# A change to a kernel

A Trainium2 kernel in raw Bass. Each change is traced through the code before it is run; then its result is given, and at the end why.

## The inputs

The reference program's inputs, by name, type and shape:

~~~text
x: float32 [2, 256, 64, 64]
L0_conv_gn_weight: float32 [256]
L0_conv_gn_bias: float32 [256]
L0_conv_qkv_weight: float32 [768, 256]
L0_conv_qkv_bias: float32 [768]
L0_conv_proj_weight: float32 [256, 256]
L0_conv_proj_bias: float32 [256]
L1_conv_gamma0: float32 [256]
L1_conv_beta0: float32 [256]
L1_conv_w0: float32 [256, 256, 3, 3]
L1_conv_gamma1: float32 [256]
L1_conv_beta1: float32 [256]
L1_conv_w1: float32 [256, 256, 3, 3]
~~~

## The kernel

This version passes the check below. Parts that the changes do not touch are left out, as marked.

~~~python
from contextlib import ExitStack
import numpy as np
import concourse.bass as bass
from concourse import mybir
ALU = mybir.AluOpType
ACT = mybir.ActivationFunctionType
F32 = mybir.dt.float32
F16 = mybir.dt.float16
AX = mybir.AxisListType
RMAX = bass.bass_isa.ReduceOp.max
P = 128
B, C, H, W = 2, 256, 64, 64
CB = C // P
HEADS = 4
HD = C // HEADS
GROUPS = 32
N = H * W
TB = 512
NB = N // TB
KT = N // P
QT = TB // P
UNITS = 2 * QT * NB
PBUF = 4
TAPS = 9
PW = W + 2
CR = 2 * TB // W
CT = CR * W
BLOCKS = H // CR
EPS = 1e-5
GN_EPS = BN_EPS = EPS
SHIFT = 32768.0
RANGE = 4096.0
GN_MAX = float(np.sqrt(C // GROUPS * N))
BN_MAX = float(np.sqrt(B * N))
GW, GB, QKVB, PB, BN0, BN1 = 0, 2, 4, 10, 12, 16
NPAR = 20
IDENT, GAVG, MASK = 0, P, 2 * P
NCONST = 2 * P + TB
POOL_TILES = {False: [kt for kt in range(KT) if kt % 4 != 3], True: [0, 1] + list(range(6, KT - 4, 3))}
DVE_TILES = {last: [kt for kt in range(KT) if kt not in POOL_TILES[last]] for last in (False, True)}
DVE_ADDS = {last: len(DVE_TILES[last]) for last in (False, True)}
POOL_ADDS = {last: len(POOL_TILES[last]) - 1 for last in (False, True)}
SPLITS = 4
THREE = [kt for kt in range(15) if kt % 4 in (1, 2)]
def units_of(kt):
    first = 2 * kt + sum(t < kt for t in THREE)
    if kt in THREE:
        return [first], [first + 1], [first + 2]
    return ([first], [], [first + 1]) if first < UNITS else ([], [], [])
PER_BATCH = 2 * (NB - 2) + NB
NORM_PARTS = {kt: n for n, kt in enumerate((15, 17, 18, 19, 21, 22, 23, 25))}
NP = len(NORM_PARTS)
def adds_until(kt, last):
    if kt in DVE_TILES[last]:
        return DVE_TILES[last].index(kt) + 1
    return max(POOL_TILES[last].index(kt), 1)
def adds_before(adds, pair, qb):
    return pair * ((NB - 1) * adds[False] + adds[True]) + qb * adds[False]
class Shared:
    pass
def build(nc, x, qkv_t, proj_t, w0_t, w1_t, par_d, const_d, out):
    x1_d = nc.dram_tensor("x1_scratch", (B, CB, P, N), F32, kind="Internal").ap()
    with ExitStack() as top:
        def sem(name):
            return top.enter_context(nc.semaphore(name))
        def sb(stack, name, shape, dt=F32):
            return stack.enter_context(nc.sbuf_tensor(name, shape, dt))
        ps = top.enter_context(nc.psum_tensor("ps", [P, 8, TB], F32))
# ... lines 69 to 80 left out
        gn_a = sb(top, "gn_a", [P, B * CB])
        gn_b = sb(top, "gn_b", [P, B * CB])
# ... lines 83 to 88 left out
        xt = sb(top, "xt", [P, 2, CB, TB])
        x_used = sem("x_used")
        x_in = [sem("x_in0"), sem("x_in1")]
        y_out = [sem("y_out0"), sem("y_out1")]
        pv_done = sem("pv_done")
        proj_ready = sem("proj_ready")
# ... lines 95 to 100 left out
        g.proj_w, g.ones, g.gn_a, g.gn_b, g.bound, g.fscale = proj_w, ones, gn_a, gn_b, bound, fscale
        g.exp_scale, g.qk_bias, g.proj_bias, g.bn_st, g.xt = exp_scale, qk_bias, proj_bias, bn_st, xt
        g.x_used, g.x_in, g.pv_done, g.proj_ready = x_used, x_in, pv_done, proj_ready
# ... lines 104 to 110 left out
            g.xn = sb(first, "xn", [P, 2, CB, TB])
# ... lines 112 to 115 left out
def sign_weights(nc, act, g, signs, layer, c):
    act.wait_ge(g.wf_in, 16 * (c + (layer * CB + 1)))
    nc.scalar.activation(signs[:, bass.ds(c, 1)].rearrange("p c t o -> p (c t o)"), g.wf[:],
                         ACT.Sign).then_inc(g.sign_done, 1)
    act.wait_ge(g.sign_done, c + (layer * CB + 1))
    nc.scalar.activation(g.wf[:], g.wf[:], ACT.Abs,
                         accum_out=g.wsum[:, layer, bass.ds(c, 1)]).then_inc(g.wsum_ready, 1)
def prologue(nc, x, qkv_t, proj_t, w0_t, par_d, const_d, g):
    par, const, ones = g.par, g.const, g.ones
    with ExitStack() as ctx:
        def sem(name):
            return ctx.enter_context(nc.semaphore(name))
        def sb(name, shape, dt=F32):
            return ctx.enter_context(nc.sbuf_tensor(name, shape, dt))
# ... lines 130 to 155 left out
        def _(sp):
            for i in range(B * CB):
                sp.dma_start(xf[:, i, :], x[i // CB, i % CB]).then_inc(xf_in[i], 16)
            for s in range(2):
                sp.dma_start(g.xn[:, s], x[0, :, :, s * TB:(s + 1) * TB].rearrange("c p n -> p c n")).then_inc(
                    g.xn_in[s], 16)
            sp.dma_start(g.wst[:].rearrange("p c j o -> p (c j o)"), qkv_t[0]).then_inc(g.w_staged, 16)
            sp.dma_start(g.wf[:], w0_t[0]).then_inc(g.wf_in, 16)
        @block.scalar
        def _(act):
            act.dma_start(wq[:].rearrange("p h c j o -> p h (c j o)"),
                          qkv_t.rearrange("h p n -> p h n")).then_inc(wq_in, 16)
            act.dma_start(par[:], par_d).then_inc(par_in, 16)
            act.dma_start(g.proj_w[:], proj_t.rearrange("c p o -> p c o")).then_inc(proj_in, 16)
            act.dma_start(const[:], const_d).then_inc(const_in, 16)
            act.wait_ge(wq_in, 16)
            nc.scalar.activation(wq_abs[:], wq[:], ACT.Abs).then_inc(wq_abs_ready, 1)
            act.wait_ge(var_ready, 1)
            nc.scalar.activation(std[:], var[:], ACT.Sqrt).then_inc(std_ready, 1)
# ... lines 175 to 189 left out
        def _(pe):
# ... lines 191 to 206 left out
            mm(g.ps[:, 1, 0:2 * B * CB], const[:, GAVG:GAVG + P], mv[:].rearrange("p a b -> p (a b)"),
               start=True, stop=True).then_inc(gmean_mm, 1)
            pe.wait_ge(dev_ready, 1)
            mm(g.ps[:, 2, 0:B * CB], const[:, GAVG:GAVG + P], dev[:], start=True, stop=True).then_inc(gdev_mm, 1)
            pe.sem_inc(g.pv_done, 1)
            pe.sem_inc(g.proj_ready, 4)
        @block.vector
        def _(dve):
            steps = [0]
            def step(ins):
                steps[0] += 1
                ins.then_inc(small, 1)
                dve.wait_ge(small, steps[0])
# ... lines 220 to 222 left out
            v.scalar_tensor_tensor(out=xnb[:], in0=apar[:, GW:GW + 2], scalar=GN_MAX, in1=apar[:, GB:GB + 2],
                                   op0=ALU.mult, op1=ALU.add).then_inc(xnb_ready, 1)
            bn = apar[:, BN0:BN0 + 8].rearrange("p (l k c) -> p l k c", l=2, k=2)
            step(v.scalar_tensor_tensor(out=cbound[:], in0=bn[:, :, 0, :], scalar=BN_MAX, in1=bn[:, :, 1, :],
                                        op0=ALU.mult, op1=ALU.add))
            def stats(i):
                dve.wait_ge(xf_in[i], 16)
                for n in range(NB):
                    last = v.bn_stats(gn_st[:, i, n, :], xf[:, i, n * TB:(n + 1) * TB])
                step(last)
                return v.bn_aggr(mv[:, i, :], gn_st[:, i].rearrange("p n s -> p (n s)"))
# ... lines 234 to 239 left out
            step(v.tensor_reduce(loc[:, 0:2], qkb[:].rearrange("p (j h) -> p j h", j=2), AX.X, ALU.max))
            v.tensor_reduce(loc[:, 2:4], cbound[:], AX.X, ALU.max).then_inc(loc_ready, 1)
            dve.wait_ge(gmean_mm, 1)
            step(v.tensor_copy(mvg[:].rearrange("p a b -> p (a b)"), g.ps[:, 1, 0:2 * B * CB]))
            step(v.tensor_tensor(tmp[:], mv[:, :, 0], mvg[:, :, 0], ALU.subtract))
            v.tensor_tensor(dev[:], tmp[:], tmp[:], ALU.mult).then_inc(dev_ready, 1)
            dve.wait_ge(bound_ready, 1)
            step(v.tensor_scalar(g.bound[:], g.bound[:], 1e-6, None, ALU.max))
# ... lines 248 to 254 left out
            v.scalar_tensor_tensor(out=var[:], in0=g.ps[:, 2, 0:B * CB], scalar=GN_EPS, in1=mvg[:, :, 1],
                                   op0=ALU.add, op1=ALU.add).then_inc(var_ready, 1)
            dve.wait_ge(std_ready, 1)
            step(v.reciprocal(var[:], std[:]))
# ... lines 259 to 264 left out
def attention(nc, x, qkv_t, w0_t, x1_d, g):
    xt, y32, wst, x1t = g.xt, g.y32, g.wst, g.y_tile
    k2, q2, own, other, xn = g.k2, g.q2, g.own, g.other, g.xn
    ident = g.const[:, IDENT:IDENT + P]
    mask = g.const[0:QT, MASK:MASK + TB].rearrange("p (a n) -> p a n", a=QT)
    with ExitStack() as ctx:
        def sem(name):
            return ctx.enter_context(nc.semaphore(name))
        def sb(name, shape, dt=F32):
            return ctx.enter_context(nc.sbuf_tensor(name, shape, dt))
# ... lines 275 to 282 left out
        rec = sb("rec", [P, TB])
        o_all = sb("o_all", [P, CB, N])
        pair_bias = sb("pair_bias", [P, 2])
        pair_gn = sb("pair_gn", [P, 2, CB])
        m_part = sb("m_part", [P, UNITS])
        m_max = sb("m_max", [P, 2 * QT])
        m_neg = sb("m_neg", [P, 2 * QT])
        ps_v = [g.ps_o, g.ps_misc]
        xn_ready = sem("xn_ready")
        y_ready = sem("y_ready")
        hi_ready = sem("hi_ready")
        split_done = sem("split_done")
        qlo_done = sem("qlo_done")
        v_copied = sem("v_copied")
        s_ready = sem("s_ready")
        exp_done = sem("exp_done")
        dve_add, pool_add = sem("dve_add"), sem("pool_add")
        tot_ready = sem("tot_ready")
        sum_ready = sem("sum_ready")
# ... lines 302 to 314 left out
        def cols(i, n=TB):
            return bass.ds(i * n, n)
        @block.sync
        def _(sp):
            def load(src, b, n, s, used):
                sp.wait_ge(g.x_used, used)
                sp.dma_start(xt[:, s], src[b, :, :, cols(n)].rearrange("c p n -> p c n")).then_inc(g.x_in[s], 16)
            def store(b, n, s):
                sp.wait_ge(x1_ready, (b * NB + n + 3) * CB)
                sp.dma_start(x1_d[b, :, :, cols(n)].rearrange("c p n -> p c n"), x1t[:, s]).then_inc(g.y_out[s], 16)
            for b in range(B):
                before = b * PER_BATCH
                for hp in range(2):
# ... lines 328 to 331 left out
                    if pair < B * 2 - 1:
                        sp.wait_ge(g.proj_ready, 4 + (pair + 1) * (3 * NB))
                        sp.dma_start(wst[:].rearrange("p c j o -> p (c j o)"),
                                     qkv_t[1 - hp]).then_inc(g.w_staged, 16)
# ... lines 336 to 345 left out
                if b < B - 1:
                    sp.wait_ge(g.wsum_ready, b + 1)
                    sp.dma_start(g.wf[:], w0_t[b + 1]).then_inc(g.wf_in, 16)
                for s in range(2):
                    store(b, NB - 2 + s, s)
        @block.gpsimd
        def _(pool):
            def split(b, hp, n2, s):
                pn = (b * 2 + hp) * NB + n2 * 2 + s
                pool.wait_ge(g.pv_done, 1 + (b * 2 + hp) * (NB * KT))
                pool.wait_ge(hi_ready, pn * 2 + 1)
                for h in range(2):
                    nc.gpsimd.tensor_tensor(q2[h][own[h], cols(n2 * 2 + s)], y32[own[h], s, 0],
                                            q1[h][own[h], cols(n2 * 2 + s)], ALU.subtract).then_inc(qlo_done, 1)
            def sums(pair, qb, first, last):
                it = pair * NB + qb
                tiles, base = POOL_TILES[last], adds_before(POOL_ADDS, pair, qb)
                for n in range(1, POOL_ADDS[last] + 1):
                    pool.wait_ge(exp_done, it * KT + (tiles[n] + 1))
                    if n > 1:
                        pool.wait_ge(pool_add, base + (n - 1))
                    elif first:
                        pool.wait_ge(sum_ready, it + 1)
                    else:
                        pool.wait_ge(tot_ready, pair * (NB - 1) + qb + 1)
                    a = prob[:, tiles[0] % PBUF] if n == 1 else acc_pool[:]
                    nc.gpsimd.tensor_tensor(acc_pool[:], a, prob[:, tiles[n] % PBUF], ALU.add).then_inc(pool_add, 1)
                if not last:
                    pool.wait_ge(pool_add, base + POOL_ADDS[last])
                    pool.wait_ge(dve_add, adds_before(DVE_ADDS, pair, qb) + DVE_ADDS[last])
                    nc.gpsimd.tensor_tensor(tot[:], acc_pool[:], acc_dve[:], ALU.add).then_inc(tot_ready, 1)
            pool.sem_inc(tot_ready, 1)
            pool.sem_inc(sum_ready, 1)
            pool.sem_inc(qlo_done, 4)
            with pool.Fori(0, B) as b:
                with pool.Fori(0, 2) as hp:
                    with pool.Fori(0, NB // 2) as n2:
                        for s in range(2):
                            split(b, hp, n2, s)
                    pair = b * 2 + hp
                    sums(pair, 0, True, False)
                    with pool.Fori(1, NB - 1) as qb:
                        sums(pair, qb, False, False)
                    sums(pair, NB - 1, False, True)
        @block.scalar
        def _(act):
            def project(b, hp, n2, s):
                pn = (b * 2 + hp) * NB + n2 * 2 + s
                for j, dst in enumerate((q1, k1)):
                    act.wait_ge(g.proj_ready, 4 + pn * 3 + j + 1)
                    if j:
                        act.wait_ge(split_done, SPLITS * (pn + 1))
                    else:
                        act.wait_ge(qlo_done, 2 + 2 * pn)
                    nc.scalar.activation(y32[:, s, j], g.ps_s[:, s, j], ACT.Identity,
                                         bias=pair_bias[:, j:j + 1],
                                         scale=g.fscale[:, j:j + 1]).then_inc(y_ready, 1)
                    act.wait_ge(y_ready, 4 + pn * 2 + (j + 1))
                    for h in range(2):
                        last = nc.scalar.activation(dst[h][own[h], cols(n2 * 2 + s)], y32[own[h], s, j], ACT.Copy)
                    if j:
                        for h in range(2):
                            last = nc.scalar.activation(k2[h][own[h], cols(n2 * 2 + s)], y32[own[h], s, j], ACT.Copy)
                    last.then_inc(hi_ready, 1)
            def softmax(pair, qb, first, last=False):
                it = pair * NB + qb
                for kt in range(KT):
# ... lines 413 to 422 left out
                if not first:
                    act.wait_ge(norm_done, it * NP)
                nc.scalar.activation(o_raw[:], g.ps_o, ACT.Copy).then_inc(o_copied, 1)
            act.sem_inc(split_done, 2 * SPLITS)
            act.sem_inc(y_ready, 4)
            with act.Fori(0, B) as b:
                with act.Fori(0, 2) as hp:
# ... lines 430 to 436 left out
                    for s in range(2):
                        act.wait_ge(g.xn_in[s], 16 * (b * 2 + hp + 1))
                        for c in range(CB):
                            nc.scalar.activation(xn[:, s, c], xn[:, s, c], ACT.Identity, bias=pair_gn[:, 1, c:c + 1],
                                                 scale=pair_gn[:, 0, c:c + 1]).then_inc(xn_ready, 1)
                    act.wait_ge(g.pv_done, 1 + it0 * KT)
                    with act.Fori(0, NB // 2) as n2:
# ... lines 444 to 451 left out
        def _(pe):
            mm = nc.tensor.matmul
            def project(b, hp, n2, s, maxima):
                it0 = (b * 2 + hp) * NB
                pn = it0 + n2 * 2 + s
                pe.wait_ge(g.w_staged, 16 * (b * 2 + hp + 1))
                pe.wait_ge(xn_ready, (pn + 1) * CB)
                pe.wait_ge(y_ready, 2 + pn * 2)
                if not maxima:
                    pe.wait_ge(x1_ready, (b * NB + 1 + s) * CB)
                for j in range(2):
                    for c in range(CB):
                        last = mm(g.ps_s[:, s, j], wst[:, c, j, :], xn[:, s, c, :], start=(c == 0), stop=(c == CB - 1))
                    last.then_inc(g.proj_ready, 1)
                    if maxima:
                        first_maxima(it0, n2 - 1, s, [2 * j, 2 * j + 1])
                pe.wait_ge(v_copied, 1 + pn)
                if not maxima:
                    pe.wait_ge(norm_done if s else o_copied, it0 * NP if s else it0)
                for t in range(QT):
                    for c in range(CB):
                        last = mm(ps_v[s][:, t * P:(t + 1) * P], xn[:, s, c, t * P:(t + 1) * P], wst[:, c, 2, :],
                                  start=(c == 0), stop=(c == CB - 1))
                    if maxima and t == 1:
                        first_maxima(it0, n2 - 1, s, [4, 5])
                last.then_inc(g.proj_ready, 1)
                if maxima:
                    first_maxima(it0, n2 - 1, s, [6, 7])
            def first_maxima(it, n2, s, units):
                if units[0] == 0:
                    pe.wait_ge(split_done, SPLITS * (it + n2 * 2 + s + 3))
                for n in units:
                    h, t = n // QT, n % QT
                    pe.wait_ge(mx_used, 1 + it * UNITS + (n2 * 2 + s) * (2 * QT) + n)
                    mm(g.ps_max[:, n % 2], q1[h][:, t * P:(t + 1) * P], k1[h][:, cols(n2 * 2 + s)],
                       start=True, stop=True).then_inc(mx_ready, 1)
            def next_maxima(it, qb, units):
                for u in units:
                    h, t, kb = u // (QT * NB), u // NB % QT, u % NB
                    pe.wait_ge(mx_used, 1 + it * UNITS + u)
                    mm(g.ps_max[:, u % 2], q1[h][:, bass.ds(qb * TB + t * P, P)], k1[h][:, kb * TB:(kb + 1) * TB],
                       start=True, stop=True).then_inc(mx_ready, 1)
            def max_rows(it):
                pe.wait_ge(m_neg_ready, it + 1)
                for h in range(2):
                    last = mm(g.ps_misc[0:QT, h * P:(h + 1) * P], m_neg[:, h * QT:(h + 1) * QT], ident,
                              start=True, stop=True)
                last.then_inc(m_rows, 1)
            def column_sums(pair, qb, last):
                if last:
                    pe.wait_ge(pool_add, adds_before(POOL_ADDS, pair, qb) + POOL_ADDS[True])
                    pe.wait_ge(dve_add, adds_before(DVE_ADDS, pair, qb) + DVE_ADDS[True])
                else:
                    pe.wait_ge(tot_ready, pair * (NB - 1) + qb + 2)
                parts = [acc_pool, acc_dve] if last else [tot]
                for part in parts:
                    for h in range(2):
                        ins = mm(g.ps_misc[own[h], :], g.ones[:, 0:HD], part[:, h * TB:(h + 1) * TB],
                                 start=(part is parts[0]), stop=(part is parts[-1]))
                ins.then_inc(sum_ready, 1)
            def values(it, kt, first):
                pe.wait_ge(exp_done, it * KT + (kt + 1))
                if kt == 0 and not first:
                    pe.wait_ge(o_copied, it)
                for h in range(2):
                    last = mm(g.ps_o[own[h], :], vals[:, kt, own[h]], prob[:, kt % PBUF, h * TB:(h + 1) * TB],
                              start=(kt == 0), stop=(kt == KT - 1))
                last.then_inc(g.pv_done, 1)
# ... lines 520 to 544 left out
            def output_projection(b, n2, s, later):
                pe.wait_ge(norm_done, b * (2 * NB * NP) + (2 * NB - later) * NP)
                pe.wait_ge(x1_ready, (b * NB + n2 * 2 + s + 1) * CB)
                for m in range(CB):
                    for c in range(CB):
                        last = mm(g.ps_s[:, s, m], g.proj_w[:, c, m * P:(m + 1) * P],
                                  o_all[:, c, cols(n2 * 2 + s)], start=(c == 0), stop=(c == CB - 1))
                last.then_inc(out_ready, 1)
            with pe.Fori(0, B) as b:
                with pe.Fori(0, 2) as hp:
# ... lines 555 to 561 left out
                    for s in range(2):
                        first_maxima(it0, NB // 2 - 1, s, range(2 * QT))
                    pe.wait_ge(qlo_done, 4 + 2 * (it0 + NB))
                    pe.wait_ge(v_copied, 2 + it0 + NB)
                    max_rows(it0)
# ... lines 567 to 577 left out
        @block.vector
        def _(dve):
            v = nc.vector
            dve.sem_inc(v_copied, 2)
            dve.sem_inc(mx_used, 2)
            dve.sem_inc(x1_ready, 2 * CB)
            dve.sem_inc(x1_used, 2 * CB)
            for s in range(2):
                dve.sem_inc(g.y_out[s], 16)
            def project(b, hp, n2, s):
                pn = (b * 2 + hp) * NB + n2 * 2 + s
                dve.wait_ge(g.x_in[s], b * (8 * PER_BATCH) + hp * (8 * (NB - 2)) + n2 * 16)
                dve.wait_ge(g.proj_ready, 1 + pn * 3)
                for c in range(CB):
                    i = bass.ds(b * CB + c, 1)
                    v.tensor_scalar(xn[:, s, c], xt[:, s, c], g.gn_a[:, i], g.gn_b[:, i],
                                    ALU.mult, ALU.add).then_inc(xn_ready, 1)
                dve.wait_ge(xn_ready, (pn + 1) * CB)
                dve.sem_inc(g.x_used, 1)
            def split_q(b, hp, n2, s):
                pn = (b * 2 + hp) * NB + n2 * 2 + s
                here = cols(n2 * 2 + s)
                dve.wait_ge(g.pv_done, 1 + (b * 2 + hp) * (NB * KT))
                dve.wait_ge(hi_ready, pn * 2 + 1)
                for h in range(2):
                    v.tensor_copy(q1[h][other[h], here], q1[h][own[h], here]).then_inc(split_done, 1)
            def split_k(b, hp, n2, s):
                pn = (b * 2 + hp) * NB + n2 * 2 + s
                here = cols(n2 * 2 + s)
                dve.wait_ge(hi_ready, pn * 2 + 2)
                for h in range(2):
                    v.tensor_tensor(k1[h][other[h], here], y32[own[h], s, 1], k1[h][own[h], here],
                                    ALU.subtract).then_inc(split_done, 1)
            def copy_v(b, hp, n2, s):
                pn = (b * 2 + hp) * NB + n2 * 2 + s
                dve.wait_ge(g.proj_ready, 4 + (pn + 1) * 3)
                v.tensor_copy(vals[:, bass.ds((n2 * 2 + s) * QT, QT), :],
                              ps_v[s].rearrange("p (t d) -> p t d", t=QT)).then_inc(v_copied, 1)
            def first_maxima(it, n2, s, units):
                for n in units:
                    dve.wait_ge(mx_ready, it * UNITS + (n2 * 2 + s) * (2 * QT) + (n + 1))
                    v.tensor_reduce(m_part[:, bass.ds(n2 * 2 + (n * NB + s), 1)], g.ps_max[:, n % 2], AX.X,
                                    ALU.max).then_inc(mx_used, 1)
            def project_step(b, hp, n2, s, last=False):
                it0 = (b * 2 + hp) * NB
                before, after = (n2 - 1 + s, 1 - s), (n2 + s, 1 - s)
                if not last:
                    project(b, hp, *after)
                first_maxima(it0, n2 - 1, s, [0, 1])
                split_q(b, hp, *before)
                first_maxima(it0, n2 - 1, s, [2, 3])
                split_k(b, hp, *before)
                first_maxima(it0, n2 - 1, s, [4, 5])
                copy_v(b, hp, *before)
                first_maxima(it0, n2 - 1, s, [6, 7])
            def next_maxima(it, units):
                for u in units:
                    dve.wait_ge(mx_ready, it * UNITS + (u + 1))
                    v.tensor_reduce(m_part[:, u:u + 1], g.ps_max[:, u % 2], AX.X, ALU.max).then_inc(mx_used, 1)
            def negate_max(it):
                dve.wait_ge(mx_used, 2 + it * UNITS + UNITS)
                v.tensor_reduce(m_max[:], m_part[:].rearrange("p (t k) -> p t k", k=NB), AX.X,
                                ALU.max).then_inc(m_max_done, 1)
                dve.wait_ge(m_max_done, it + 1)
                v.tensor_scalar(m_neg[:], m_max[:], -1.0 / SHIFT, None, ALU.mult).then_inc(m_neg_ready, 1)
            def write_max_rows(it, qb):
                dve.wait_ge(m_rows, it + 1)
                for h in range(2):
                    s0 = other[h].start
                    v.tensor_tensor(q2[h][s0:s0 + QT, cols(qb)].rearrange("p (a n) -> p a n", a=QT),
                                    g.ps_misc[0:QT, h * P:(h + 1) * P].unsqueeze(1).to_broadcast([QT, QT, P]),
                                    mask, ALU.mult).then_inc(q2_ready, 1)
            def normalize(it, hp, qb, part, parts):
                size = TB // parts
                c = slice(part * size, (part + 1) * size)
                if part == 0:
                    dve.wait_ge(sum_ready, it + 2)
                    dve.wait_ge(o_copied, it + 1)
                v.reciprocal(rec[:, c], g.ps_misc[:, c]).then_inc(rec_done, NP // parts)
                dve.wait_ge(rec_done, it * NP + (part + 1) * (NP // parts))
                v.tensor_tensor(o_all[:, bass.ds(hp, 1), bass.ds(qb * TB + part * size, size)].rearrange(
                    "p a n -> p (a n)"), o_raw[:, c], rec[:, c], ALU.mult).then_inc(norm_done, NP // parts)
            def query_block(it, pair, hp, qb, first, with_max):
                adds, tiles, base = 0, DVE_TILES[not with_max], adds_before(DVE_ADDS, pair, qb)
                for kt in range(KT + 1):
# ... lines 663 to 665 left out
                    if kt - 1 in tiles:
                        dve.wait_ge(exp_done, it * KT + kt)
                        tile = prob[:, (kt - 1) % PBUF]
                        if adds:
                            dve.wait_ge(dve_add, base + adds)
                            v.tensor_tensor(acc_dve[:], acc_dve[:], tile, ALU.add).then_inc(dve_add, 1)
                        else:
                            dve.wait_ge(sum_ready if first else tot_ready,
                                        it + 1 if first else pair * (NB - 1) + qb + 1)
                            v.tensor_copy(acc_dve[:], tile).then_inc(dve_add, 1)
# ... lines 676 to 682 left out
            def residual(b, n2, s):
                nn = b * NB + n2 * 2 + s
                dve.wait_ge(out_ready, nn + 1)
                dve.wait_ge(g.x_in[s], b * (8 * PER_BATCH) + 16 * (NB - 2) + (n2 + 1) * 16)
                dve.wait_ge(g.y_out[s], 16 * (b * (NB // 2) + n2 + 1))
                dve.wait_ge(x1_used, (nn + 1) * CB)
                for m in range(CB):
                    v.scalar_tensor_tensor(out=x1t[:, s, m], in0=g.ps_s[:, s, m],
                                           scalar=g.proj_bias[:, m:m + 1], in1=xt[:, s, m],
                                           op0=ALU.add, op1=ALU.add).then_inc(x1_ready, 1)
                dve.wait_ge(x1_ready, (nn + 3) * CB)
                dve.sem_inc(g.x_used, 1)
            def statistics(b, n2, s):
                nn = b * NB + n2 * 2 + s
                for m in range(CB):
                    v.bn_stats(g.bn_st[:, m, bass.ds(nn, 1), :].rearrange("p a s -> p (a s)"),
                               x1t[:, s, m]).then_inc(x1_used, 1)
            with dve.Fori(0, B) as b:
                with dve.Fori(0, 2) as hp:
                    pair = b * 2 + hp
                    it0 = pair * NB
                    split_q(b, hp, 0, 0)
                    split_k(b, hp, 0, 0)
                    copy_v(b, hp, 0, 0)
                    dve.wait_ge(xn_ready, (it0 + 2) * CB)
                    project(b, hp, 1, 0)
                    with dve.Fori(1, NB // 2 - 1) as n2:
                        for s in range(2):
                            project_step(b, hp, n2, s)
                    project_step(b, hp, NB // 2 - 1, 0)
                    project_step(b, hp, NB // 2 - 1, 1, True)
                    split_q(b, hp, NB // 2 - 1, 1)
                    split_k(b, hp, NB // 2 - 1, 1)
                    copy_v(b, hp, NB // 2 - 1, 1)
                    for s in range(2):
                        first_maxima(it0, NB // 2 - 1, s, range(2 * QT))
                    negate_max(it0)
                    write_max_rows(it0, 0)
                    query_block(it0, pair, hp, 0, True, True)
                    with dve.Fori(1, NB - 1) as qb:
# ... lines 723 to 734 left out
def convolutions(nc, x1_d, w1_t, out, g):
    with ExitStack() as ctx:
        def sem(name):
            return ctx.enter_context(nc.semaphore(name))
        def sb(name, shape, dt=F32):
            return ctx.enter_context(nc.sbuf_tensor(name, shape, dt))
        rows = sb("rows", [P, 2, CB, CR + 2, W])
        comb = sb("comb", [P, CB, 4, CR // 2, W])
        parts = sb("parts", [P, 2, CB, 2, 4, CR // 2, PW], F16)
# ... lines 744 to 755 left out
        bn_a = sb("bn_a", [P, 2, CB])
        bn_b = sb("bn_b", [P, 2, CB])
        signs = (g.signs0, signs1)
        res = [t[:].rearrange("p a c n -> p (a c n)").rearrange("p (m n) -> p m n", m=CB) for t in (g.xt, g.y_tile)]
        border = sem("border")
        small = sem("bn_small")
        bvar_ready, bstd_ready, bn_ready = sem("bvar_ready"), sem("bstd_ready"), sem("bn_ready")
        wsum_mm, scale_ready = sem("wsum_mm"), sem("scale_ready")
        wmid_step = sem("wmid_step")
        rows_in = [sem("rows_in0"), sem("rows_in1")]
        relu_done = sem("relu_done")
        zero_rows = sem("zero_rows")
        comb_done = sem("comb_done")
        hi_done, lo_done = sem("hi_done"), sem("lo_done")
        conv_ready = sem("conv_ready")
        half_done = sem("half_done")
        mid_done = sem("mid_done")
        conv_evac = sem("conv_evac")
        stats_done = sem("stats_done")
# ... lines 775 to 777 left out
        def where(k):
            b, q = k // BLOCKS % B, k % BLOCKS
            return b, q, max(q * CR - 1, 0), min((q + 1) * CR + 1, H)
        def slot_rows(k):
            b, q, first, end = where(k)
            return slice(first - (q * CR - 1), end - (q * CR - 1))
        @block.sync
        def _(sp):
            def load_rows(k):
                b, q, first, end = where(k)
                if k >= 2:
                    sp.wait_ge(comb_done, (k - 1) * CB)
                sp.dma_start(rows[:, k % 2, :, slot_rows(k), :].rearrange("p c r w -> p c (r w)"),
                             x1_d[b, :, :, first * W:end * W].rearrange("c p n -> p c n")).then_inc(rows_in[k % 2], 16)
            def load_weights(c):
                sp.wait_ge(g.wsum_ready, CB + c)
                sp.dma_start(g.wf[:], w1_t[c]).then_inc(g.wf_in, 16)
            def load_residual(k):
                b, q, _, _ = where(k)
                sp.dma_start(res[k % 2], x1_d[b, :, :, q * CT:(q + 1) * CT].rearrange("c p n -> p c n")).then_inc(
                    res_in[k % 2], 16)
            for b in range(B):
                for s in range(2):
                    sp.wait_ge(g.y_out[s], 16 + 16 * (b + 1) * NB // 2)
                for q in range(BLOCKS):
                    load_rows(b * BLOCKS + q)
# ... lines 804 to 807 left out
            for k in range(B * BLOCKS):
                b, q, _, _ = where(k)
                sp.wait_ge(res_done, (k + 1) * CB)
                sp.dma_start(out[b, :, :, q * CT:(q + 1) * CT].rearrange("c p n -> p c n"), res[k % 2]).then_inc(
                    res_out[k % 2], 16)
                if k + 2 < B * BLOCKS:
                    sp.wait_ge(res_out[k % 2], 16 * (k // 2 + 1))
                    load_residual(k + 2)
            for s in range(2):
                sp.wait_ge(res_out[s], 16 * B * BLOCKS // 2)
        @block.gpsimd
        def _(pool):
            edges = parts[:].rearrange("p s c h k r w -> p (s c h k r) w")
            nc.gpsimd.memset(edges[:, :, 0:1], 0.0).then_inc(border, 1)
            nc.gpsimd.memset(edges[:, :, PW - 1:PW], 0.0).then_inc(border, 1)
            for l in range(2):
                for c in range(CB):
                    pool.wait_ge(g.sign_done, l * CB + c + 1)
                    g0, g1, g2 = (signs[l][:, c, 3 * i:3 * (i + 1), :] for i in range(3))
                    plus, minus = wmid[:, l, c, 0], wmid[:, l, c, 1]
                    base = (l * CB + c) * 3
                    nc.gpsimd.tensor_tensor(minus, g0, g2, ALU.add).then_inc(wmid_step, 1)
                    pool.wait_ge(wmid_step, base + 1)
                    nc.gpsimd.tensor_tensor(plus, minus, g1, ALU.add).then_inc(wmid_step, 1)
                    pool.wait_ge(wmid_step, base + 2)
                    nc.gpsimd.tensor_tensor(minus, minus, g1, ALU.subtract).then_inc(wmid_step, 1)
            for k in range(B * BLOCKS):
                b, q, _, _ = where(k)
                pool.wait_ge(res_in[k % 2], 16 * (k // 2 + 1))
                for m in range(CB):
                    pool.wait_ge(conv_evac, CB + (B * BLOCKS + k) * CB + m + 1)
                    nc.gpsimd.tensor_tensor(res[k % 2][:, m], res[k % 2][:, m], hid[:, m, b, q * CT:(q + 1) * CT],
                                            ALU.add).then_inc(res_done, 1)
        @block.scalar
        def _(act):
            def relu(l, k):
                b, q, first, end = where(k)
                dst = rows[:, k % 2, :, slot_rows(k), :]
                if l == 0:
                    act.wait_ge(rows_in[k % 2], 16 * (k // 2 + 1))
                else:
                    act.wait_ge(comb_done, (k - 1) * CB)
                for c in range(CB):
                    src = dst[:, c] if l == 0 else hid[:, c, b, first * W:end * W].rearrange("p (r w) -> p r w", w=W)
                    nc.scalar.activation(dst[:, c], src, ACT.Relu, bias=bn_b[:, l, c:c + 1],
                                         scale=bn_a[:, l, c:c + 1]).then_inc(relu_done, 1)
            def split_hi(k):
                if k >= 2:
                    act.wait_ge(conv_ready, (k - 1) * CB)
                for c in range(CB):
                    act.wait_ge(comb_done, k * CB + c + 1)
                    nc.scalar.activation(parts[:, k % 2, c, 0].rearrange("p k r w -> p (k r) w")[:, :, 1:W + 1],
                                         comb[:, c].rearrange("p k r w -> p (k r) w"), ACT.Copy).then_inc(hi_done, 1)
            def half(l, k):
                for m in range(CB):
                    act.wait_ge(conv_ready, k * CB + m + 1)
                    act.wait_ge(mid_done, k * CB + m + 1)
                    nc.scalar.activation(half1[:, m], g.ps[:, 4 * m + 1, :], ACT.Copy,
                                         scale=cs[:, l, 1:2]).then_inc(half_done, 1)
            for l in range(2):
                act.wait_ge(bvar_ready, l + 1)
                nc.scalar.activation(bstd[:], bvar[:], ACT.Sqrt).then_inc(bstd_ready, 1)
# ... lines 870 to 884 left out
        def _(pe):
            def weights(l, c, pos, dx):
                if pos in (1, 2):
                    return wmid[:, l, c, pos - 1, dx]
                return signs[l][:, c, (0 if pos == 0 else 6) + dx]
            def products(l, k2, s):
                k = k2 * 2 + s + l * B * BLOCKS
                for m in range(CB):
                    pe.wait_ge(conv_evac, k * CB + (m + 1))
                    if m:
                        pe.wait_ge(scale_ready, l + 1)
                    for c in range(CB):
                        pe.wait_ge(lo_done, k * CB + (c + 1))
                        pe.wait_ge(wmid_step, (l * CB + c + 1) * 3)
                        for pos in range(4):
                            for dx in range(3):
                                for h in range(2):
                                    last = nc.tensor.matmul(
                                        g.ps[:, 4 * m + pos, :], weights(l, c, pos, dx)[:, m * P:(m + 1) * P],
                                        parts[:, s, c, h, pos, :, dx:dx + W],
                                        start=(c + dx + h == 0), stop=(c == CB - 1 and dx == 2 and h == 1))
                    last.then_inc(conv_ready, 1)
            pe.sem_inc(conv_evac, CB)
            for l in range(2):
                pe.wait_ge(g.wsum_ready, (l + 1) * CB)
# ... lines 910 to 920 left out
        def _(dve):
            v = nc.vector
            steps = [0]
            def step(ins):
                steps[0] += 1
                ins.then_inc(small, 1)
                dve.wait_ge(small, steps[0])
            def batch_norm(l):
                par, col = g.par, (BN0, BN1)[l]
                for m in range(CB):
                    step(v.bn_aggr(bmv[:, m, :], g.bn_st[:, m].rearrange("p n s -> p (n s)")))
                v.tensor_scalar(bvar[:], bmv[:, :, 1], BN_EPS, None, ALU.add).then_inc(bvar_ready, 1)
                dve.wait_ge(bstd_ready, l + 1)
                step(v.reciprocal(brs[:], bstd[:]))
                step(v.tensor_tensor(btmp[:], brs[:], par[:, col:col + 2], ALU.mult))
                step(v.tensor_scalar(bn_a[:, l, :], btmp[:], g.fscale[:, 2 + l:3 + l], None, ALU.mult))
                step(v.tensor_tensor(brs[:], bmv[:, :, 0], btmp[:], ALU.mult))
                step(v.tensor_tensor(btmp[:], par[:, col + 2:col + 4], brs[:], ALU.subtract))
                v.tensor_scalar(bn_b[:, l, :], btmp[:], g.fscale[:, 2 + l:3 + l], None, ALU.mult).then_inc(bn_ready, 1)
            def layer_scale(l):
                dve.wait_ge(wsum_mm, l + 1)
                step(v.tensor_scalar(wmean[:], g.ps[:, 7, 0:1], 1.0 / (C * C * TAPS * RANGE), None, ALU.mult))
                step(v.tensor_tensor(cs[:, l, 0:1], wmean[:], g.bound[:, 2 + l:3 + l], ALU.mult))
                for i, f in ((1, 0.5), (2, -0.5), (3, -1.0)):
                    last = v.tensor_scalar(cs[:, l, i:i + 1], cs[:, l, 0:1], f, None, ALU.mult)
                last.then_inc(scale_ready, 1)
                dve.wait_ge(scale_ready, l + 1)
            def combine(k):
                b, q, _, _ = where(k)
                slot = rows[:, k % 2]
                edge = 0 if q == 0 else CR + 1 if q == BLOCKS - 1 else None
                if edge is not None:
                    dve.wait_ge(comb_done, max(k - 1, 0) * CB)
                    v.memset(slot[:, :, edge, :], 0.0).then_inc(zero_rows, 1)
                    dve.wait_ge(zero_rows, 2 * (k // BLOCKS) + (1 if q == 0 else 2))
                if k:
                    dve.wait_ge(lo_done, k * CB)
                for c in range(CB):
                    dve.wait_ge(relu_done, k * CB + c + 1)
                    r = [slot[:, c, i:i + CR - 1:2, :] for i in range(4)]
                    for pos, (i, j, op) in enumerate(((0, 2, ALU.subtract), (1, 2, ALU.add), (2, 1, ALU.subtract),
                                                      (1, 3, ALU.subtract))):
                        last = v.tensor_tensor(comb[:, c, pos], r[i], r[j], op)
                    last.then_inc(comb_done, 1)
            def split_lo(k):
                for c in range(CB):
                    dve.wait_ge(hi_done, k * CB + c + 1)
                    hi, lo = (parts[:, k % 2, c, h].rearrange("p k r w -> p (k r) w")[:, :, 1:W + 1] for h in range(2))
                    v.tensor_tensor(lo, comb[:, c].rearrange("p k r w -> p (k r) w"), hi,
                                    ALU.subtract).then_inc(lo_done, 1)
            def evacuate(l, k):
                b, q, _, _ = where(k)
                for m in range(CB):
                    dve.wait_ge(half_done, k * CB + m + 1)
                    prod = g.ps[:, 4 * m:4 * m + 4, :].rearrange("p k (r w) -> p k r w", w=W)
                    dst = hid[:, m, b, q * CT:(q + 1) * CT].rearrange("p (r t w) -> p t r w", t=2, w=W)
                    for i in range(2):
                        last = v.scalar_tensor_tensor(out=mid[:, m, i], in0=g.ps[:, 4 * m + 2, :],
                                                      scalar=cs[:, l, 1 + i:2 + i], in1=half1[:, m],
                                                      op0=ALU.mult, op1=ALU.add)
                    last.then_inc(mid_done, 1)
                    dve.wait_ge(mid_done, (k + 1) * CB + m + 1)
                    for i in range(2):
                        last = v.scalar_tensor_tensor(out=dst[:, i], in0=prod[:, 3 * i],
                                                      scalar=cs[:, l, 3 * i:3 * i + 1],
                                                      in1=mid[:, m, i].rearrange("p (r w) -> p r w", w=W),
                                                      op0=ALU.mult, op1=ALU.add)
                    last.then_inc(conv_evac, 1)
                    dve.wait_ge(conv_evac, (k + 1) * CB + m + 1)
                    if l == 0:
                        for j in range(2):
                            n = q * 2 + j
                            v.bn_stats(g.bn_st[:, m, b * NB + n, :],
                                       hid[:, m, b, n * TB:(n + 1) * TB]).then_inc(stats_done, 1)
            dve.sem_inc(mid_done, CB)
            for l in range(2):
                if l:
                    dve.wait_ge(stats_done, B * NB * CB)
                batch_norm(l)
                k0, k1 = l * B * BLOCKS, (l + 1) * B * BLOCKS
                for k in range(k0, k1 + 1):
                    if k < k1:
                        combine(k)
                        split_lo(k)
                    if k == k0:
                        layer_scale(l)
                    else:
                        evacuate(l, k - 1)
def constants():
    c = np.zeros((P, NCONST), np.float32)
    c[:, IDENT:IDENT + P] = np.eye(P)
    size = C // GROUPS
    c[:, GAVG:GAVG + P] = np.kron(np.eye(P // size), np.ones((size, size))) / size
    for t in range(QT):
        c[t, MASK + t * P:MASK + (t + 1) * P] = 1.0
    return c
def columns(*vectors):
    return np.ascontiguousarray(np.concatenate([np.asarray(v).reshape(-1, P) for v in vectors]).T)
def kernel(**inputs):
# ... lines 1020 to 1034 left out
    args = [nc.dram_tensor(f"in_{k}", v.shape, F32, kind="ExternalInput").ap() for k, v in arrays.items()]
    args.append(nc.dram_tensor("out_y", (B, CB, P, N), F32, kind="ExternalOutput").ap())
# ... lines 1037 to 1040 left out
~~~

## The check

Each version is built for the chip and then run in the instruction-level simulator with its race detector on. The run must end, and the outputs must be finite and agree with the reference within bounds. A version can fail by a data race, a semaphore race, a deadlock, NaN or inf, wrong values, a read of memory that it has not written, or a refusal by the build. The simulator fills memory that was never written with NaN and refuses most reads of bytes that still belong to an earlier tile.

## Change 1, to the kernel above

~~~diff
--- before.py
+++ after.py
@@ -289,6 +289,7 @@
         m_neg = sb("m_neg", [P, 2 * QT])
         ps_v = [g.ps_o, g.ps_misc]
         xn_ready = sem("xn_ready")
+        xn_begun = sem("xn_begun")
         y_ready = sem("y_ready")
         hi_ready = sem("hi_ready")
         split_done = sem("split_done")
@@ -357,6 +358,18 @@
                 for h in range(2):
                     nc.gpsimd.tensor_tensor(q2[h][own[h], cols(n2 * 2 + s)], y32[own[h], s, 0],
                                             q1[h][own[h], cols(n2 * 2 + s)], ALU.subtract).then_inc(qlo_done, 1)
+            def normalize_input(b, hp, n2, s):
+                pn = (b * 2 + hp) * NB + n2 * 2 + s
+                pool.wait_ge(g.x_in[s], b * (8 * PER_BATCH) + hp * (8 * (NB - 2)) + n2 * 16)
+                pool.wait_ge(g.proj_ready, 1 + pn * 3)
+                pool.wait_ge(qlo_done, 2 + 2 * pn)
+                pool.sem_inc(xn_begun, 1)
+                for c in range(CB):
+                    nc.gpsimd.tensor_scalar(xn[:, s, c], xt[:, s, c], pair_gn[:, 0, c:c + 1], pair_gn[:, 1, c:c + 1],
+                                            ALU.mult, ALU.add).then_inc(xn_ready, 1)
+                pool.wait_ge(xn_ready, (pn + 1) * CB)
+                pool.wait_ge(g.x_used, b * PER_BATCH + hp * (NB - 2) + n2 * 2 + s)
+                pool.sem_inc(g.x_used, 1)
             def sums(pair, qb, first, last):
                 it = pair * NB + qb
                 tiles, base = POOL_TILES[last], adds_before(POOL_ADDS, pair, qb)
@@ -379,10 +392,14 @@
             pool.sem_inc(qlo_done, 4)
             with pool.Fori(0, B) as b:
                 with pool.Fori(0, 2) as hp:
-                    with pool.Fori(0, NB // 2) as n2:
+                    pair = b * 2 + hp
+                    with pool.Fori(0, NB // 2 - 1) as n2:
                         for s in range(2):
                             split(b, hp, n2, s)
-                    pair = b * 2 + hp
+                            pool.wait_ge(xn_ready, (pair * NB + 2) * CB)
+                            normalize_input(b, hp, n2 + 1, s)
+                    for s in range(2):
+                        split(b, hp, NB // 2 - 1, s)
                     sums(pair, 0, True, False)
                     with pool.Fori(1, NB - 1) as qb:
                         sums(pair, qb, False, False)
@@ -584,16 +601,6 @@
             dve.sem_inc(x1_used, 2 * CB)
             for s in range(2):
                 dve.sem_inc(g.y_out[s], 16)
-            def project(b, hp, n2, s):
-                pn = (b * 2 + hp) * NB + n2 * 2 + s
-                dve.wait_ge(g.x_in[s], b * (8 * PER_BATCH) + hp * (8 * (NB - 2)) + n2 * 16)
-                dve.wait_ge(g.proj_ready, 1 + pn * 3)
-                for c in range(CB):
-                    i = bass.ds(b * CB + c, 1)
-                    v.tensor_scalar(xn[:, s, c], xt[:, s, c], g.gn_a[:, i], g.gn_b[:, i],
-                                    ALU.mult, ALU.add).then_inc(xn_ready, 1)
-                dve.wait_ge(xn_ready, (pn + 1) * CB)
-                dve.sem_inc(g.x_used, 1)
             def split_q(b, hp, n2, s):
                 pn = (b * 2 + hp) * NB + n2 * 2 + s
                 here = cols(n2 * 2 + s)
@@ -618,11 +625,9 @@
                     dve.wait_ge(mx_ready, it * UNITS + (n2 * 2 + s) * (2 * QT) + (n + 1))
                     v.tensor_reduce(m_part[:, bass.ds(n2 * 2 + (n * NB + s), 1)], g.ps_max[:, n % 2], AX.X,
                                     ALU.max).then_inc(mx_used, 1)
-            def project_step(b, hp, n2, s, last=False):
+            def project_step(b, hp, n2, s):
                 it0 = (b * 2 + hp) * NB
-                before, after = (n2 - 1 + s, 1 - s), (n2 + s, 1 - s)
-                if not last:
-                    project(b, hp, *after)
+                before = (n2 - 1 + s, 1 - s)
                 first_maxima(it0, n2 - 1, s, [0, 1])
                 split_q(b, hp, *before)
                 first_maxima(it0, n2 - 1, s, [2, 3])
@@ -704,13 +709,9 @@
                     split_q(b, hp, 0, 0)
                     split_k(b, hp, 0, 0)
                     copy_v(b, hp, 0, 0)
-                    dve.wait_ge(xn_ready, (it0 + 2) * CB)
-                    project(b, hp, 1, 0)
-                    with dve.Fori(1, NB // 2 - 1) as n2:
+                    with dve.Fori(1, NB // 2) as n2:
                         for s in range(2):
                             project_step(b, hp, n2, s)
-                    project_step(b, hp, NB // 2 - 1, 0)
-                    project_step(b, hp, NB // 2 - 1, 1, True)
                     split_q(b, hp, NB // 2 - 1, 1)
                     split_k(b, hp, NB // 2 - 1, 1)
                     copy_v(b, hp, NB // 2 - 1, 1)
@@ -762,7 +763,7 @@
         bvar_ready, bstd_ready, bn_ready = sem("bvar_ready"), sem("bstd_ready"), sem("bn_ready")
         wsum_mm, scale_ready = sem("wsum_mm"), sem("scale_ready")
         wmid_step = sem("wmid_step")
-        rows_in = [sem("rows_in0"), sem("rows_in1")]
+        rows_in = [[sem(f"rows_in{s}{c}") for c in range(CB)] for s in range(2)]
         relu_done = sem("relu_done")
         zero_rows = sem("zero_rows")
         comb_done = sem("comb_done")
@@ -786,9 +787,10 @@
             def load_rows(k):
                 b, q, first, end = where(k)
                 if k >= 2:
-                    sp.wait_ge(comb_done, (k - 1) * CB)
-                sp.dma_start(rows[:, k % 2, :, slot_rows(k), :].rearrange("p c r w -> p c (r w)"),
-                             x1_d[b, :, :, first * W:end * W].rearrange("c p n -> p c n")).then_inc(rows_in[k % 2], 16)
+                    sp.wait_ge(comb_done, (k - 1) * CB * 4)
+                for c in range(CB):
+                    sp.dma_start(rows[:, k % 2, c, slot_rows(k), :].rearrange("p r w -> p (r w)"),
+                                 x1_d[b, c, :, first * W:end * W]).then_inc(rows_in[k % 2][c], 16)
             def load_weights(c):
                 sp.wait_ge(g.wsum_ready, CB + c)
                 sp.dma_start(g.wf[:], w1_t[c]).then_inc(g.wf_in, 16)
@@ -843,11 +845,11 @@
             def relu(l, k):
                 b, q, first, end = where(k)
                 dst = rows[:, k % 2, :, slot_rows(k), :]
-                if l == 0:
-                    act.wait_ge(rows_in[k % 2], 16 * (k // 2 + 1))
-                else:
-                    act.wait_ge(comb_done, (k - 1) * CB)
                 for c in range(CB):
+                    if l == 0:
+                        act.wait_ge(rows_in[k % 2][c], 16 * (k // 2 + 1))
+                    else:
+                        act.wait_ge(comb_done, (k - 1) * CB * 4)
                     src = dst[:, c] if l == 0 else hid[:, c, b, first * W:end * W].rearrange("p (r w) -> p r w", w=W)
                     nc.scalar.activation(dst[:, c], src, ACT.Relu, bias=bn_b[:, l, c:c + 1],
                                          scale=bn_a[:, l, c:c + 1]).then_inc(relu_done, 1)
@@ -855,9 +857,10 @@
                 if k >= 2:
                     act.wait_ge(conv_ready, (k - 1) * CB)
                 for c in range(CB):
-                    act.wait_ge(comb_done, k * CB + c + 1)
-                    nc.scalar.activation(parts[:, k % 2, c, 0].rearrange("p k r w -> p (k r) w")[:, :, 1:W + 1],
-                                         comb[:, c].rearrange("p k r w -> p (k r) w"), ACT.Copy).then_inc(hi_done, 1)
+                    for pos in range(4):
+                        act.wait_ge(comb_done, (k * CB + c) * 4 + pos + 1)
+                        nc.scalar.activation(parts[:, k % 2, c, 0, pos, :, 1:W + 1], comb[:, c, pos],
+                                             ACT.Copy).then_inc(hi_done, 1)
             def half(l, k):
                 for m in range(CB):
                     act.wait_ge(conv_ready, k * CB + m + 1)
@@ -894,9 +897,9 @@
                     if m:
                         pe.wait_ge(scale_ready, l + 1)
                     for c in range(CB):
-                        pe.wait_ge(lo_done, k * CB + (c + 1))
                         pe.wait_ge(wmid_step, (l * CB + c + 1) * 3)
                         for pos in range(4):
+                            pe.wait_ge(lo_done, k * (CB * 4) + (c * 4 + pos + 1))
                             for dx in range(3):
                                 for h in range(2):
                                     last = nc.tensor.matmul(
@@ -950,24 +953,21 @@
                 slot = rows[:, k % 2]
                 edge = 0 if q == 0 else CR + 1 if q == BLOCKS - 1 else None
                 if edge is not None:
-                    dve.wait_ge(comb_done, max(k - 1, 0) * CB)
+                    dve.wait_ge(comb_done, max(k - 1, 0) * CB * 4)
                     v.memset(slot[:, :, edge, :], 0.0).then_inc(zero_rows, 1)
                     dve.wait_ge(zero_rows, 2 * (k // BLOCKS) + (1 if q == 0 else 2))
-                if k:
-                    dve.wait_ge(lo_done, k * CB)
                 for c in range(CB):
                     dve.wait_ge(relu_done, k * CB + c + 1)
+                    if k:
+                        dve.wait_ge(lo_done, ((k - 1) * CB + c + 1) * 4)
                     r = [slot[:, c, i:i + CR - 1:2, :] for i in range(4)]
                     for pos, (i, j, op) in enumerate(((0, 2, ALU.subtract), (1, 2, ALU.add), (2, 1, ALU.subtract),
                                                       (1, 3, ALU.subtract))):
-                        last = v.tensor_tensor(comb[:, c, pos], r[i], r[j], op)
-                    last.then_inc(comb_done, 1)
-            def split_lo(k):
-                for c in range(CB):
-                    dve.wait_ge(hi_done, k * CB + c + 1)
-                    hi, lo = (parts[:, k % 2, c, h].rearrange("p k r w -> p (k r) w")[:, :, 1:W + 1] for h in range(2))
-                    v.tensor_tensor(lo, comb[:, c].rearrange("p k r w -> p (k r) w"), hi,
-                                    ALU.subtract).then_inc(lo_done, 1)
+                        v.tensor_tensor(comb[:, c, pos], r[i], r[j], op).then_inc(comb_done, 1)
+                    for pos in range(4):
+                        dve.wait_ge(hi_done, (k * CB + c) * 4 + pos + 1)
+                        hi, lo = (parts[:, k % 2, c, h, pos, :, 1:W + 1] for h in range(2))
+                        v.tensor_tensor(lo, comb[:, c, pos], hi, ALU.subtract).then_inc(lo_done, 1)
             def evacuate(l, k):
                 b, q, _, _ = where(k)
                 for m in range(CB):
@@ -1001,7 +1001,6 @@
                 for k in range(k0, k1 + 1):
                     if k < k1:
                         combine(k)
-                        split_lo(k)
                     if k == k0:
                         layer_scale(l)
                     else:
~~~

### Trace

1. The diff, in order.
 - `xn_begun`: a new semaphore, incremented by Pool.
 - Pool `normalize_input` touches `xn`, `xt`, `pair_gn`, `x_in`, `proj_ready`, `qlo_done`, `xn_ready`, `x_used`.
 - Pool's loop runs n2 = 0..2 with `split`, a wait and `normalize_input(n2 + 1)`, then two more splits.
 - DVE `project` goes, with its calls and waits; the DVE loop becomes `Fori(1, NB // 2)`.
 - `rows_in` becomes one semaphore per slot and c; `load_rows` issues a DMA per c; `relu` waits per c.
 - `comb_done`, `hi_done` and `lo_done` count per (c, pos); `split_lo` folds into `combine`; PE waits per pos.

2. `xn_begun`: only `pool.sem_inc(xn_begun, 1)` mentions it. Nothing waits on it, so it orders nothing and blocks nothing.

3. Operands of `normalize_input`. `xn` and `xt` are F32 SBUF [P, 512]; `pair_gn[:, 0, c:c + 1]` is an F32 [P, 1] column in SBUF. No PSUM operand appears, which is the Trainium skill's GPSIMD prohibition. Are scale and bias the right way round? ACT uses `scale=pair_gn[:, 0, ...]`, `bias=pair_gn[:, 1, ...]`; Pool multiplies by column 0 and adds column 1. They agree.

4. Who fills `pair_gn` before Pool reads it? The fill is left out, within 430 to 436, but ACT's printed normalization reads it and then does `.then_inc(xn_ready, 1)`. Pool waits `xn_ready, (pair * NB + 2) * CB`: 4 for pair 0, 20 for pair 1. That count includes both ACT blocks of the pair, so ACT's reads have finished. Could ACT refill it for the next pair under Pool's read? ACT gets there after that pair's softmax, whose scores rest on PE's `xn_ready, (pn + 1) * CB`, which covers Pool's last block. Closed.

5. Counts for `xn` and `xt`, with NB = 8, CB = 2, PER_BATCH = 20.
 - Block 2 (n2 = 1, s = 0, pair 0): `x_in[0]` ≥ 16, one load; `proj_ready` ≥ 7 = 4 + 3, block 0 projected, so slot 0 of `xn` is free; `qlo_done` ≥ 6 = 4 + 2, Pool's own split of block 0.
 - Block 7: `x_in[1]` ≥ 48, the third load; `proj_ready` ≥ 22 = 4 + 6·3, blocks 0..5; `qlo_done` ≥ 16 = 4 + 6·2.
 - Pair 1, block 10: `x_in[0]` ≥ 48 + 16 = 64.
 - Batch 1, block 18: 160 + 16 = 176; batch 0 makes 3 + 3 + 4 = 10 loads per slot, 160. All right.
 After the two ops Pool waits for `xn_ready` (pn + 1)·2, so its reads of `xt` are complete before `x_used` rises.

6. `x_used`: the new wait is `b * PER_BATCH + hp * (NB - 2) + n2 * 2 + s`, 2 for the very first block, before any printed increment. Does it hang? No printed line of `attention` gives `x_used` a start value; `prologue`, which primes `pv_done` and `proj_ready`, is partly left out. With a start of 2 the wait equals the value exactly each time: block 3 needs 3 = 2 + 1; pair 1's first needs 8 = 2 + 6; batch 1's first needs 22 = 2 + 20 (12 Pool, 8 residual). The formula fits a two-slot primed counter at every boundary. An unprimed counter would hang, but no printed line shows that.

7. Two engines increment `x_used`: is their order fixed? DVE's `residual` waits `out_ready`, which rests on that batch's `norm_done`, hence on `pool_add`; Pool does those adds after its `x_used` increments. Back the other way, Pool's wait for 22 cannot pass until all residual increments have arrived. Those residuals need nothing from batch 1's blocks 2 on: PE's projection of batch 1's block 1 already waits `x1_ready` ≥ 20 = 4 + 16, all eight. Ordered, and no cycle.

8. `xn_ready` has ACT and Pool as incrementers. Within a pair Pool starts after ACT's four. ACT's next four follow the pair's softmax, whose sums Pool executes after its own last `xn_ready` wait. No wait can be met by a foreign increment.

9. Does interleaving on Pool deadlock the projection? PE block 2 needs `xn_ready` ≥ 6, so Pool's split(0), so `hi_ready` ≥ 1, ACT's block 0. It also needs `v_copied` ≥ 3 (copy of block 0), and its maxima need `split_done` ≥ 12 (block 0). DVE's split of block 1 waits for the first maxima of that step, but nothing in PE block 2 needs block 1's split. Pool's split(1) follows `normalize_input` of block 2, and ACT block 2 needs only `qlo_done` ≥ 6. Middle trip, block 5: `proj_ready` ≥ 16 = blocks 0..3. At the end split(6) and split(7) raise `qlo_done` to 20, which PE's `4 + 2 * (it0 + NB)` wants. It flows.

10. Removed DVE waits: did other DVE work rely on them? `split_q` has `pv_done` and `hi_ready`, `split_k` has `hi_ready`, `copy_v` has `proj_ready`, `first_maxima` has `mx_ready`, `residual` has `x_in` and `out_ready`. Each keeps its own guard. The loop n2 = 1..3, s = 0, 1 gives the same six `project_step` calls; the last covers block 6, and block 7 follows explicitly.

11. `load_rows`, k = 2: `comb_done` ≥ 8 = all (c, pos) of k = 0; k = 7 needs 48, through k = 5. Each c has its own semaphore, so completions of two DMAs in flight never mix, the danger the Trainium skill's DMA page describes. `relu` for c waits `rows_in[k % 2][c]` ≥ 16·(k // 2 + 1) and touches only c. In layer 1, k = 8 waits 56, combine 6 finished, so the slot is free.

12. `split_hi`: `(k * CB + c) * 4 + pos + 1`; k = 0 gives 1..8, k = 15 ends at 128 = 16·8. Views `parts[:, k % 2, c, 0, pos, :, 1:W + 1]` and `comb[:, c, pos]` are both [P, 8, 64]. The border memsets lie in columns 0 and PW - 1, outside.

13. `combine`: may DVE overwrite `comb[:, c]` while ACT still reads block k - 1? The wait `lo_done ≥ ((k - 1) * CB + c + 1) * 4` covers all four low parts of that c; each was issued after the matching `hi_done`, so ACT has finished reading. The low part reads `comb` after a `hi_done` that rests on `comb_done`, so DVE's own write has landed. Its write into `parts` is safe against PE because that `hi_done` follows ACT's `conv_ready` ≥ (k - 1)·2. The edge memset waits `max(k - 1, 0) * CB * 4`, the readers of block k - 2.

14. New order on DVE: c = 1 is combined only after c = 0's low parts. ACT's `split_hi` for c = 0 asks only for c = 0, and `relu` finishes both c in one call. The ACT call loop is left out; its printed bodies before `split_hi(k)` need no `comb` of k beyond what DVE has issued. No cycle.

15. PE: `lo_done ≥ k * 8 + c * 4 + pos + 1` precedes each pos; k = 15, c = 1, pos = 3 wants 128, the final count. Low after high covers both halves h. Start flags and banks 4m + pos are unchanged.

16. Weighing: no fault follows from a printed line. The riskiest access is Pool's write of `xn` beside PE's reads, closed by `pool.wait_ge(g.proj_ready, 1 + pn * 3)`; the main uncertainty is the unprinted start value of `x_used`, which the wait formula fits if it is 2. A pass is expected.

Verdict before the run: it passes the check (chance of passing: 83 in 100).

### Result

The version passed the check.

## Why change 1 passed

A near version failed with a data race:

~~~text
RaceCondition: Serialization hazard (Pool instruction with Q7 core 0 reading SBUF partitions 64-79 then Pool instruction with Q7 core 4 reading SBUF partitions 64-79): the earlier instruction is Pool instruction #16 and engine Pool is only synchronized with Pool instructions through #13 when the current instruction issues; two Q7 cores both reading, or both writing, the same 16 SBUF partitions at the same time can corrupt data and hang the Pool engine (seen on trn2 hardware). Make the Pool engine wait for the earlier instruction's completion before it issues the current one.
Earlier instruction:
[cut]
~~~

From that version to this one:

~~~diff
--- before.py
+++ after.py
@@ -290,4 +290,5 @@
         ps_v = [g.ps_o, g.ps_misc]
         xn_ready = sem("xn_ready")
+        xn_begun = sem("xn_begun")
         y_ready = sem("y_ready")
         hi_ready = sem("hi_ready")
@@ -362,8 +363,11 @@
                 pool.wait_ge(g.x_in[s], b * (8 * PER_BATCH) + hp * (8 * (NB - 2)) + n2 * 16)
                 pool.wait_ge(g.proj_ready, 1 + pn * 3)
+                pool.wait_ge(qlo_done, 2 + 2 * pn)
+                pool.sem_inc(xn_begun, 1)
                 for c in range(CB):
                     nc.gpsimd.tensor_scalar(xn[:, s, c], xt[:, s, c], pair_gn[:, 0, c:c + 1], pair_gn[:, 1, c:c + 1],
                                             ALU.mult, ALU.add).then_inc(xn_ready, 1)
                 pool.wait_ge(xn_ready, (pn + 1) * CB)
+                pool.wait_ge(g.x_used, b * PER_BATCH + hp * (NB - 2) + n2 * 2 + s)
                 pool.sem_inc(g.x_used, 1)
             def sums(pair, qb, first, last):
~~~

The easiest place to break was Pool's own order. `split` issues two instructions on `own[h]`; the second starts at partition 64, as the message's core 0 on 64-79 shows (the definition of `own` is left out). `normalize_input` then issues `tensor_scalar` on all 128 partitions, where core 4 works on 64-79. The GPSIMD page of the Trainium skill says consecutive Pool instructions are no barrier between cores; the message adds that even two reads of the same 16 partitions by different cores are a hazard on trn2.

The protecting line is `pool.wait_ge(qlo_done, 2 + 2 * pn)`. `qlo_done` starts at 4 and gains 2 per split; block 2 waits for 6, block 7 for 16, in each case exactly the split issued just before. The near version lacked it: its message names core 0, then core 4, on 64-79, with Pool synchronized only through #13 when #16 mattered. Pool's waits on `x_in` and `proj_ready` there did not cover that split.

The opposite order, `tensor_scalar` then the next split, is held by `pool.wait_ge(xn_ready, (pn + 1) * CB)`, which the near version already had. The differing lines also add the `x_used` wait and `xn_begun`; nothing waits on `xn_begun`, and the message does not test the `x_used` wait.

The trace in hindsight. Step 5 quoted the deciding wait and counted it correctly, "`qlo_done` ≥ 6 = 4 + 2, Pool's own split of block 0", but no step asked about two Q7 cores on the same partitions, so the pass was reached without its main risk. Step 16 named Pool's write of `xn` beside PE's reads as riskiest; the near run points to Pool against Pool.

Step 9 is false in "ACT block 2 needs only `qlo_done` ≥ 6": `project` also waits for `proj_ready` ≥ 11 and 12, `split_done` ≥ 12 and its own `y_ready`. Its "nothing in PE block 2 needs block 1's split" is false too: unit 4 of the maxima inside PE block 2 waits for `mx_used` ≥ 5 = 2 + 3, and DVE reduces unit 2 only after `split_q` of block 1. That split needs ACT block 1 and so PE block 1, which comes before PE block 2, so the flow still holds.

Step 6's doubt is settled: `x_used` reaches at least 2 before the first wait. Steps 4, 6, 7 and 14 rested partly on left-out lines (`pair_gn` fill, `x_used` start, PE and ACT call loops).

To carry over. When work moves onto Pool beside Pool instructions on operands with another start partition, map the Q7 cores of both from their start partitions, and check for a completion wait between them, for shared reads too.
